# A change to a kernel

A Trainium2 kernel in raw Bass. Each change is traced through the code before it is run; then its result is given, and at the end why.

## The inputs

From the reference program:

~~~python
kernel_name = 'mk_metaformer_d2_conv_nhwc768_r2_f59fe3'
~~~

The reference program's inputs, by name, type and shape:

~~~text
x: float32 [1, 32, 32, 384]
L0_conv_qkv_w: float32 [1152, 384]
L0_conv_qkv_b: float32 [1152]
L0_conv_proj_w: float32 [384, 384]
L0_conv_proj_b: float32 [384]
L0_ffn_gate_w: float32 [8, 384]
L0_ffn_gate_b: float32 [8]
L0_ffn_w_fc: float32 [8, 1536, 384]
L0_ffn_b_fc: float32 [8, 1536]
L0_ffn_w_proj: float32 [8, 384, 1536]
L0_ffn_b_proj: float32 [8, 384]
L1_conv_wq: float32 [384, 384]
L1_conv_bq: float32 [384]
L1_conv_wk: float32 [384, 384]
L1_conv_bk: float32 [384]
L1_conv_wv: float32 [384, 384]
L1_conv_bv: float32 [384]
L1_conv_wo: float32 [384, 384]
L1_conv_bo: float32 [384]
L1_conv_attn_biases: float32 [12, 2]
L1_conv_ln1_g: float32 [384]
L1_conv_ln1_b: float32 [384]
L1_conv_ln3_g: float32 [384]
L1_conv_ln3_b: float32 [384]
L1_conv_w1: float32 [384, 1536]
L1_conv_b1: float32 [1536]
L1_conv_w2: float32 [1536, 384]
L1_conv_b2: float32 [384]
L1_ffn_gate_w: float32 [384, 6]
L1_ffn_gate_b: float32 [6]
L1_ffn_w1: float32 [6, 384, 1536]
L1_ffn_b1: float32 [6, 1536]
L1_ffn_w2: float32 [6, 1536, 384]
L1_ffn_b2: float32 [6, 384]
~~~

## The kernel

This version passes the check below. Parts that the changes do not touch are left out, as marked.

~~~python
from contextlib import ExitStack
from itertools import groupby
import numpy as np
import concourse.bass as bass
from concourse import mybir
F32 = mybir.dt.float32
F32R = mybir.dt.float32r
BF16 = mybir.dt.bfloat16
U32 = mybir.dt.uint32
I32 = mybir.dt.int32
ALU = mybir.AluOpType
ACT = mybir.ActivationFunctionType
AX = mybir.AxisListType
P = 128
T = 1024
C = 384
META = 4
W = C + META
F = 1536
NT = T // P
NC_ = C // P
NF = F // P
H = 12
D = C // H
HPC = P // D
SCALE = float(D) ** -0.5
HALF = 512
NH = T // HALF
S = 32
V = P // S
ROPE = 8
E0, E1 = 8, 6
EM = 8
# ... lines 34 to 37 left out
NARROW = 256
TILES = EM + TOP * T // NARROW
MOST = T // NARROW
ROWS = TILES + MOST + 2
REGION = T + NARROW
SLOTS = -(-(EM * REGION + WIDE) // T) * T
HALVES = 2
TH = NT // HALVES
QT = T // NARROW
H_RING = 3
HELD = 4 * C
STEPS = 9
QUARTER = 256
NQ = T // QUARTER
HEADS = (0, 4, 8, 1, 2, 3, 5, 6, 7, 9, 10, 11)
DONE_AT = (5, 8, 11)
POOL_HEADS = 2
ROW_DMAS = 4 * (HPC - 1) - (POOL_HEADS - 1)
GROUP = 4
# ... lines 57 to 71 stand in the diff
def maxima_order():
    order = []
    for h in range(H):
        for t in range(NT):
            for half in range(NH):
                order.append(("tile", h, t, half))
            if h and t == NEG - 1:
                order.append(("turn", h - 1, 0, 0))
    order.append(("turn", H - 1, 0, 0))
    return order
# ... lines 82 to 88 stand in the diff
    def sem(name):
        return ctx.enter_context(nc.semaphore(name))
    grouped = [nc.dram_tensor(f"grouped{n}", (SLOTS, W), F32, kind="Internal").ap() for n in range(2)]
    residual = [nc.dram_tensor("residual0", (T + P, C), F32, kind="Internal").ap(), out]
    LN_PE = {0: 0, 1: NT, 3: 2 * NT, 4: 3 * NT, 5: 4 * NT}
# ... lines 94 to 105 left out
    with ExitStack() as turned:
        xT = sb("xT", [P, NC_, T], F32, turned)
# ... lines 108 to 110 left out
    xT_lo = sb("xT_lo", [P, NC_, T], F32R)
    xn = sb("xn", [P, XN_RING, C])
    held = xn[:, :, :].rearrange("p r c -> p (r c)")
    def h_tile(f, n_own):
        at = f % (HELD // n_own) * n_own
        return held[:, at:at + n_own]
# ... lines 117 to 138 left out
    attT = xT
    with ExitStack() as att:
        q_stack = sb("q_stack", [P, H, T], F32R, att)
        k_stack = sb("k_stack", [P, H, T], F32R, att)
        v_tok = sb("v_tok", [P, NT, C], F32, att)
        b_o = sb("b_o", [P, C], F32, att)
        ones_v = sb("ones_v", [P, D], F32, att)
        neg_max = sb("neg_max", [P, H, NT], F32, att)
        row_max = sb("row_max", [P, H, NT, NH], F32, att)
        variate = sb("variate", [P, 12, H], F32, att)
        key_of = sb("key_of", [P, P], BF16, att)
        bias_of = sb("bias_of", [P, H, P], BF16, att)
        trig = sb("trig", [P, 2, NT, ROPE], F32, att)
        shift = sb("shift", [NT, 2, P], F32R, att)
        with ExitStack() as early:
            w_qkv = sb("w_qkv", [P, NC_, 3 * C], F32, early)
            b_qkv = sb("b_qkv", [P, 3 * C], F32, early)
            stage = sb("stage", [P, 2, 4, NC_, QUARTER], F32R, early)
            qk_tok = sb("qk_tok", [P, 2 * C], F32, early)
# ... lines 158 to 164 stand in the diff
        w2 = sb("w2", [P, NF, C], F32, ff)
        w1_hi = sb("w1_hi", [P, NC_, F], F32R, ff)
        w1_lo = sb("w1_lo", [P, NC_, F], F32R, ff)
        w2_hi = sb("w2_hi", [P, NF, C], F32R, ff)
        w2_lo = sb("w2_lo", [P, NF, C], F32R, ff)
# ... lines 170 to 211 left out
        combT = sb("combT", [8, T], F32, ff)
    y_tile = x_res
    bank = ctx.enter_context(nc.psum_tensor("bank", [P, 8, HALF], F32))
    G = {}
    def named(name):
        if name not in G:
            G[name] = sem(name)
        return G[name]
# ... lines 220 to 227 stand in the diff
    block = ctx.enter_context(nc.Block())
    @block.sync
    def _(sp):
        def load(name, dst, src):
            sp.dma_start(dst, src).then_inc(named(name), 16)
            loads[name] = loads.get(name, 0) + 16
        def attention_weights(n, pre):
            load(f"{pre}w", w_qkv[:, :, :], a[f"{pre}qkv"].rearrange("(c p) n -> p c n", p=P))
            load(f"{pre}w", b_qkv[:, :], a[f"{pre}bqkv"].partition_broadcast(P))
            load(f"{pre}bias_o", b_o[:, :], a[f"{pre}bo"].partition_broadcast(P))
        def stacks(n, pre):
            sp.wait_ge(named("ones_c"), 1)
            sp.dma_start(k_stack[ROW_MAX:ROW_MAX + 1, :, :].rearrange("p h (t q) -> p (h t) q", t=NT).bitcast(F32),
                         ones[0:H * NT, :]).then_inc(named(f"{pre}ones_row"), 16)
            for qr in range(NQ):
                sp.wait_ge(*since(n, "lo", 2 * (qr + 1)))
                tok = slice(qr * QUARTER, (qr + 1) * QUARTER)
                for j in range(HPC):
                    done = named(f"{pre}stack{qr % 2}" if j else f"{pre}first{qr % 2}")
                    by_pool = j < POOL_HEADS
                    for stack, block_at, kind in ((q_stack, 1, 1), (q_stack, 2, 0), (k_stack, 2, 3),
                                                  (k_stack, 1, 2))[:3 if by_pool else 4]:
                        sp.dma_start(stack[D * block_at:D * block_at + D, j:H:HPC, tok].bitcast(F32),
                                     stage[D * j:D * j + D, qr % 2, kind, :, :].bitcast(F32)).then_inc(done, 16)
            for i in range(2):
                sp.wait_ge(named(f"{pre}first{i}"), 16 * 3 * NQ // 2)
                sp.wait_ge(named(f"{pre}stack{i}"), 16 * ROW_DMAS * NQ // 2)
# ... lines 255 to 264 stand in the diff
            sp.dma_start(w1[:, :, :], w1_src.rearrange("(c p) n -> p c n", p=P)).then_inc(named(f"{pre}w1_in"), 16)
            if index:
                sp.wait_ge(named(f"{pre}w2_lo"), NG * index)
            sp.dma_start(w2[:, :, :], w2_src.rearrange("(c p) n -> p c n", p=P)).then_inc(named(f"{pre}w2_in"), 16)
        def later_experts(n, pre, n_e):
            src1 = a[f"{pre}w1"].rearrange("e k n -> (e k) n")
            src2 = a[f"{pre}w2"].rearrange("e k n -> (e k) n")
            sp.wait_ge(named("plan"), n + 1)
            for r in range(1, n_e):
                lane = sp.value_load(plan[0:1, 3, r:r + 1], min_val=0, max_val=n_e - 1)
                weights(n, pre, n + r, src1[bass.ds(lane * C, C), :], src2[bass.ds(lane * F, F), :])
        def put_residual(n, pre):
            for half in range(NH):
                of_half = slice(half * NT // NH, (half + 1) * NT // NH)
                sp.wait_ge(named("b2_add"), NT * n + (half + 1) * NT // NH)
                sp.dma_start(residual[n][half * HALF:half * HALF + HALF, :].rearrange("(t p) c -> p t c", p=P),
                             x_res[:, of_half, :]).then_inc(named(f"{pre}put"), 16)
            sp.dma_start(residual[n][T:T + P, :], x_res[:, 0, :]).then_inc(named(f"{pre}put"), 16)
        for half in range(2):
# ... lines 284 to 291 left out
        sp.wait_ge(*since(0, "pv", H * NT))
        sp.wait_ge(*since(0, "den_mm", PAIRS))
        weights(0, "l0", 0, a["l0w1"][0], a["l0w2"][0])
        sp.wait_ge(*since(0, "proj_add", NT))
# ... lines 296 to 299 left out
        sp.wait_ge(named("all_out"), 1)
        for q in range(NT // 2):
            sp.dma_start(x_res[:, 2 * q:2 * q + 2, :],
# ... lines 303 to 308 left out
        sp.wait_ge(*since(1, "pv", H * NT))
        sp.wait_ge(*since(1, "den_mm", PAIRS))
        weights(1, "l1", 0, a["mlp_w1"], a["mlp_w2"])
        sp.wait_ge(*since(1, "proj_add", NT))
# ... lines 313 to 315 left out
        sp.wait_ge(named("ff_add"), NT)
# ... lines 317 to 319 left out
        sp.wait_ge(named("all_out"), 2)
    TABLES = 8
    CONST = 16 * 5
    CLEARED = 16 * 2 * (SLOTS // T)
    FFC = [32, 64, 80]
    def variate_tables(pool):
        done = named("vt")
        n = [0]
        def step(ins):
            n[0] += 1
            ins.then_inc(done, 1)
            pool.wait_ge(done, n[0])
# ... lines 332 to 345 left out
        own = variate[:, 8, :]
# ... lines 347 to 360 left out
        for h in range(H):
            pool.tensor_scalar(bias_of[:, h, :], key_of[:, :], own[:, h:h + 1], None,
                               ALU.mult).then_inc(named("bias_of"), 1)
    def tables(pool):
        done = named("tables")
        pool.memset(tri[:, :], 0.0).then_inc(done, 1)
        pool.wait_ge(done, 1)
        pool.affine_select(out=tri[:, :], in_=tri[:, :], compare_op=ALU.is_ge, fill=1.0, base=0,
                           pattern=[[-1, P]], channel_multiplier=1).then_inc(done, 1)
        pool.memset(ones_b[:, :], 1.0).then_inc(done, 1)
        pool.iota(tile_no[:, :], pattern=[[1, ROWS]], base=0, channel_multiplier=0,
                  allow_small_or_imprecise_dtypes=True).then_inc(done, 1)
        pool.memset(rows[:, :, :], 0.0).then_inc(done, 1)
        pool.memset(nothing[:, :, :], 0.0).then_inc(done, 1)
        pool.iota(nobody[:, :], pattern=[[0, 1]], base=T + 1, channel_multiplier=1,
                  allow_small_or_imprecise_dtypes=True).then_inc(done, 1)
        rank_tables(pool)
        pool.iota(lanes[:, :], pattern=[[1, EM]], base=0, channel_multiplier=0,
                  allow_small_or_imprecise_dtypes=True).then_inc(done, 1)
        pool.wait_ge(done, TABLES)
# ... lines 381 to 386 left out
    def rank_tables(pool):
        done, n = named("ranked"), 0
        for k in range(2):
            pool.iota(ranked[:, k, 0, 1:EM], pattern=[[-1, EM - 1]], base=EM - 2, channel_multiplier=0,
                      allow_small_or_imprecise_dtypes=True).then_inc(done, 1)
            pool.memset(ranked[:, k, 0, 0:1], 2.0e6).then_inc(done, 1)
            n += 2
            for value, of in runs(RANK_N[k]):
                pool.memset(ranked[:, k, 1, of], float(value)).then_inc(done, 1)
                pool.memset(ranked[:, k, 2, of], float(-(-value // P))).then_inc(done, 1)
                n += 2
                for j in range(MOST):
                    pool.memset(ranked[:, k, 3 + j, of], float(value * (j or -1))).then_inc(done, 1)
                    n += 1
        pool.wait_ge(done, n)
    def clear(pool, i):
        for to in grouped:
            pool.dma_start(to[:, :].rearrange("(p i t) c -> p i (t c)", p=P, t=NT)[:, i],
                           rows[:, :, :].rearrange("p t c -> p (t c)")).then_inc(named("cleared"), 16)
    def exchange(pool, n, pre, n_e):
        for half in range(HALVES):
# ... lines 408 to 414 left out
        y_sb, y_out, step = named(f"{pre}y_sb"), named(f"{pre}y_out"), named(f"{pre}whose")
# ... lines 416 to 419 left out
        pool.iota(tokens_out[:, 0:1], pattern=[[0, 1]], base=T, channel_multiplier=1).then_inc(named("dummies"), 1)
# ... lines 421 to 430 left out
        for r in range(n_e):
# ... lines 432 to 436 left out
            with pool.Fori(0, n_tiles) as i:
                g = first + i
                gb = first_block + i * blocks
                for f in range(NF):
                    pool.wait_ge(named(f"{pre}h_hi"), g * NF + (f + 1))
                    pool.tensor_tensor(h_lo[:, f, 0:n_own], h_tile(f, n_own),
                                       h_hi[:, f, 0:n_own].bitcast(F32), ALU.subtract).then_inc(named(f"{pre}h_lo"), 1)
# ... lines 444 to 454 left out
                pool.tensor_tensor(same[:, :], same[:, :], whose[:, :, 3], ALU.mult).then_inc(step, 1)
                pool.tensor_scalar(absent[:, :], absent[:, :], nobody[:, 0:1], -1.0, ALU.mult, ALU.add).then_inc(step, 1)
# ... lines 457 to 464 left out
                for b in range(blocks):
                    own = min(P, n_own - b * P)
# ... lines 467 to 469 left out
                    pool.indirect_dma_start(residual[n][:, :],
                                            bass.IndirectOffsetOnAxis(ap=tokens_out[0:own, b:b + 1], axis=0),
                                            y_tile[0:own, b, :], None, compute_op=ALU.add).then_inc(y_out, 16)
# ... lines 473 to 476 left out
        pool.wait_ge(y_out, (first_block + of_last * -(-RANK_N[n][n_e - 1] // P)) * 16 + PUT)
        pool.wait_ge(named(f"{pre}turn"), first_block + of_last * -(-RANK_N[n][n_e - 1] // P) + 1)
        pool.tensor_tensor(turn_of[:, :], same[:, :], gate[:, :], ALU.add).then_inc(named("all_out"), 1)
    def low_by_pool(pool, pre, index):
# ... lines 481 to 488 stand in the diff
            for j in range(POOL_HEADS):
                ins = pool.tensor_copy(k_stack[D:2 * D, j:H:HPC, t * P:(t + 1) * P],
                                       stage[D * j:D * j + D, t // 2 % 2, 2, :,
# ... lines 492 to 497 stand in the diff
                clear(pool, g // (NT // 2) - 1)
            pool.wait_ge(*since(n, "exp", 2 * g + 2))
            if g >= PAIR_RING:
# ... lines 501 to 506 stand in the diff
        pool.wait_ge(named("id0"), 1)
        pool.affine_select(out=ident[:, :], in_=ident[:, :], compare_op=ALU.not_equal, fill=1.0, base=0,
                           pattern=[[-1, P]], channel_multiplier=1).then_inc(named("ident"), 1)
        pool.memset(ones[:, :], 1.0).then_inc(named("ones_c"), 1)
        pool.wait_ge(named("ident"), 1)
        pool.wait_ge(named("ones_c"), 1)
        for n, pre in enumerate(("l0", "l1")):
            if n:
                pool.wait_ge(named("all_out"), 1)
            pool.memset(ones_v[:, :], 1.0).then_inc(named("ones"), 1)
            if n:
                variate_tables(pool)
                pool.wait_ge(named("bias_of"), H)
# ... lines 520 to 524 left out
            if not n:
                tables(pool)
            middle_rows(pool, n)
            acc = flat if n else x_res
            pool.wait_ge(named(f"{pre}bias_o"), 16)
# ... lines 530 to 536 stand in the diff
                    tok = slice(t * P, (t + 1) * P)
                    pool.wait_ge(named("xT"), LN_PE[4] + t + 1)
                    pool.tensor_copy(rows_hi[:, t, 0:C].rearrange("p (c q) -> p c q", c=NC_),
                                     xT[:, :, tok]).then_inc(named("xT_hi"), 1)
                low_by_pool(pool, pre, 1)
            else:
# ... lines 543 to 545 left out
                pool.wait_ge(*since(n, "proj_add", NT))
# ... lines 547 to 552 left out
    def _(dve):
        chain = [0]
        def step(ins):
            chain[0] += 1
            ins.then_inc(named("dve_chain"), 1)
            dve.wait_ge(named("dve_chain"), chain[0])
# ... lines 559 to 561 left out
        def root(k, variance, eps, half=None):
            of = slice(0, NT) if half is None else slice(half * NT // 2, (half + 1) * NT // 2)
            dve.tensor_scalar(var_eps[:, of], variance[:, of], eps, None, ALU.add).then_inc(named("var"), 1)
            dve.wait_ge(named("std"), ROOTS[k] + (half or 0) + 1)
            step(dve.reciprocal(rstd0[:, of], std[:, of]))
            step(dve.tensor_tensor(newton[:, of], rstd0[:, of], rstd0[:, of], ALU.mult))
            step(dve.tensor_tensor(newton[:, of], newton[:, of], var_eps[:, of], ALU.mult))
            step(dve.tensor_scalar(newton[:, of], newton[:, of], -0.5, 1.5, ALU.mult, ALU.add))
            step(dve.tensor_tensor(rstd[:, of], newton[:, of], rstd0[:, of], ALU.mult))
        def normalize_twice(eps, eps_then):
# ... lines 572 to 574 left out
            step(dve.tensor_tensor(newton[:, :], rstd[:, :], rstd[:, :], ALU.mult))
            step(dve.tensor_tensor(newton[:, :], newton[:, :], bn_mv[:, :, 1], ALU.mult))
            step(dve.tensor_copy(rstd0[:, :], newton[:, :]))
            root(3, rstd0[:, :], eps_then)
            step(dve.tensor_tensor(newton[:, :], rstd[:, :], rstd_both[:, :], ALU.mult))
            for t in range(NT):
                if t >= XN_RING:
                    dve.wait_ge(named("ln_tr"), LN_PE[3] + t - XN_RING + 1)
                dve.tensor_scalar(xn[:, t % XN_RING, :], x_res[:, t, :], bn_mv[:, t, 0:1], newton[:, t:t + 1],
                                  ALU.subtract, ALU.mult).then_inc(named("xn"), 1)
            for t in range(NT):
                dve.tensor_scalar(flat[:, t, :], x_res[:, t, :], bn_mv[:, t, 0:1], rstd_both[:, t:t + 1],
                                  ALU.subtract, ALU.mult).then_inc(named("flat"), 1)
        def normalize(k, src, eps, dst=None, half=None):
# ... lines 589 to 591 left out
            for t in tiles_of:
# ... lines 593 to 596 left out
                to = dst[:, t, :] if dst is not None else xn[:, t % XN_RING, :]
                dve.tensor_scalar(to, src[:, t, :], bn_mv[:, t, 0:1], rstd[:, t:t + 1],
                                  ALU.subtract, ALU.mult).then_inc(named("xn"), 1)
        def qkv(n, pre):
# ... lines 601 to 603 left out
            for t in range(NT + 1):
# ... lines 605 to 616 left out
                if t:
# ... lines 618 to 622 left out
                    for i in range(2):
                        tok = slice(P * (u % 2), P * (u % 2) + P)
                        ins = dve.tensor_tensor(stage[:, u // 2 % 2, 2 * i + 1, :, tok],
                                                bank[:, 6 + i, 0:C].rearrange("p (c q) -> p c q", c=NC_),
                                                stage[:, u // 2 % 2, 2 * i, :, tok].bitcast(F32), ALU.subtract)
                    ins.then_inc(named("lo"), 1)
                if t < NT:
                    dve.wait_ge(*since(n, "v_mm", t + 1))
                    dve.tensor_tensor(v_tok[:, t, :], bank[:, b + 2, 0:C], b_qkv[:, 2 * C:3 * C],
                                      ALU.add).then_inc(named("v"), 1)
        def rope(t):
            cos = trig[:, 0, t, :].unsqueeze(1).to_broadcast([P, H, ROPE])
            sin = trig[:, 1, t, :].unsqueeze(1).to_broadcast([P, H, ROPE])
            for i in range(2):
                qk = qk_tok[:, C * i:C * i + C].rearrange("p (h d) -> p h d", h=H)
                x1, x2 = qk[:, :, 0:ROPE], qk[:, :, D // 2:D // 2 + ROPE]
                dve.tensor_tensor(rot[:, 0], x1, cos, ALU.mult)
                dve.tensor_tensor(rot[:, 1], x2, sin, ALU.mult)
                dve.tensor_tensor(rot[:, 2], x2, cos, ALU.mult)
                step(dve.tensor_tensor(rot[:, 3], x1, sin, ALU.mult))
                dve.tensor_tensor(x1, rot[:, 0], rot[:, 1], ALU.subtract)
# ... lines 644 to 647 left out
        def attention(n, pre):
            order = maxima_order()
            at = [0]
            def maxima(count):
                for _ in range(count):
                    if at[0] == len(order):
                        return
# ... lines 655 to 661 stand in the diff
                            dve.tensor_reduce(neg_max[:, h, :], row_max[:, h, :, :], AX.X, ALU.max,
                                              negate=True).then_inc(named("neg"), 1)
# ... lines 664 to 689 stand in the diff
                dve.wait_ge(*since(n, "bo", NT))
                dve.tensor_tensor(acc[:, t, :], acc[:, t, :], bank[:, t % 4, 0:C],
                                  ALU.add).then_inc(named("proj_add"), 1)
                dve.wait_ge(*since(n, "proj_add", t + 1))
                if n:
# ... lines 695 to 699 left out
        def gating(k, n_e, half):
            of = slice(TH * half, TH * half + TH)
            if half == 0:
# ... lines 703 to 706 left out
                step(dve.tensor_scalar(region[:, :], lanes[:, :], float(REGION), None, ALU.mult))
# ... lines 708 to 717 left out
            dve.tensor_tensor(gates[:, 0, of], top[:, of, 1], top[:, of, 0], ALU.subtract).then_inc(named("gap"), 1)
# ... lines 719 to 725 left out
        def slots(k, n_e, half):
            of = slice(TH * half, TH * half + TH)
# ... lines 728 to 733 left out
            for j in range(TOP):
                ins = dve.tensor_tensor(picked[:, j, of], pick[:, j, of], place[:, of, :], ALU.mult)
            step(ins)
            step(dve.tensor_reduce(slot_f[:, :, of], picked[:, :, of, :], AX.X, ALU.add))
# ... lines 738 to 740 left out
            step(dve.reciprocal(gates[:, 3, of], gates[:, 2, of]))
            step(dve.tensor_tensor(gates[:, 2, of], gates[:, 1, of], gates[:, 3, of], ALU.mult))
            dve.tensor_copy(row_second[:, of], gates[:, 2, of])
            dve.tensor_tensor(row_excess[:, of], gates[:, 3, of], gates[:, 2, of],
                              ALU.subtract).then_inc(named("slots"), 1)
        def planning(k, n_e):
# ... lines 747 to 750 left out
            step(dve.scalar_tensor_tensor(out=key[:, :], in0=by_lane[:, 0, :], scalar=float(EM),
                                          in1=ranked[:, k, 0, :], op0=ALU.mult, op1=ALU.add))
            step(dve.tensor_tensor(beats[:, :, :], key[:, :].unsqueeze(1).to_broadcast(square),
                                   key[:, :].unsqueeze(2).to_broadcast(square), ALU.is_gt))
            step(dve.tensor_reduce(rank[:, :], beats[:, :, :], AX.X, ALU.add))
# ... lines 756 to 786 left out
        def output_bias(k):
            for j, gate in ((0, 3), (1, 2)):
                to = comb if j else comb2
# ... lines 790 to 800 left out
        def high_weights(pre, index):
            dve.wait_ge(named(f"{pre}w1_in"), 16 * index + 16)
            for i in range(NG):
                own = slice(F // NG * i, F // NG * (i + 1))
                dve.tensor_copy(w1_hi[:, :, own], w1[:, :, own]).then_inc(named(f"{pre}w1_hi"), 1)
                low_weights(pre, index, False, i)
        def low_weights(pre, index, second, only=None):
            for i in range(NG) if only is None else (only,):
                if second:
                    own = slice(GROUP * i, GROUP * i + GROUP)
                    dve.wait_ge(named(f"{pre}w2_hi"), NG * index + i + 1)
                    dve.tensor_tensor(w2_lo[:, own, :], w2[:, own, :], w2_hi[:, own, :].bitcast(F32),
                                      ALU.subtract).then_inc(named(f"{pre}w2_lo"), 1)
                else:
                    own = slice(F // NG * i, F // NG * (i + 1))
                    dve.wait_ge(named(f"{pre}w1_hi"), NG * index + i + 1)
                    dve.tensor_tensor(w1_lo[:, :, own], w1[:, :, own], w1_hi[:, :, own].bitcast(F32),
                                      ALU.subtract).then_inc(named(f"{pre}w1_lo"), 1)
        def experts(k, pre, n_e):
            def rows_low(g):
                for b in range(NB):
                    own = slice(b * P, b * P + P)
                    dve.wait_ge(named(f"{pre}x_hi"), NB * g + (b + 1))
                    dve.tensor_tensor(xt_lo[:, :, own], bank[:, 3 + b, 0:C].rearrange("p (c q) -> p c q", c=NC_),
                                      xt_hi[:, :, own].bitcast(F32), ALU.subtract).then_inc(named(f"{pre}x_lo"), 1)
# ... lines 826 to 828 left out
            for r in range(n_e):
# ... lines 830 to 834 left out
                if r + 1 < n_e:
                    high_weights(pre, k + r + 1)
                    for i in range(NG):
# ... lines 838 to 843 left out
                        own = slice(GROUP * i, GROUP * i + GROUP)
                        dve.tensor_copy(w2_hi[:, own, :], w2[:, own, :]).then_inc(named(f"{pre}w2_hi"), 1)
# ... lines 846 to 850 left out
        def mlp(normalize_half):
            for t in range(NT):
                tok = slice(t * P, (t + 1) * P)
                dve.wait_ge(named("xT_hi"), t + 1)
                dve.tensor_tensor(xT_lo[:, :, tok], xT[:, :, tok],
                                  rows_hi[:, t, 0:C].rearrange("p (c q) -> p c q", c=NC_).bitcast(F32),
                                  ALU.subtract).then_inc(named("xT_low"), 1)
            low_weights("l1", 0, True)
            for q in range(QT):
                for f in range(NF):
                    at = NF * q + f
                    dve.wait_ge(named("hT_hi"), at + 1)
                    dve.tensor_tensor(h_lo[:, f, 0:NARROW], h_tile(f, NARROW),
                                      h_hi[:, f, 0:NARROW].bitcast(F32), ALU.subtract).then_inc(named("hT_low"), 1)
# ... lines 865 to 882 left out
        for half in range(2):
# ... lines 884 to 899 left out
    def _(act):
        preloads = [0]
        def root(k, half=None):
            of = slice(0, NT) if half is None else slice(half * NT // 2, (half + 1) * NT // 2)
            act.wait_ge(named("var"), ROOTS[k] + (half or 0) + 1)
            act.activation(std[:, of], var_eps[:, of], ACT.Sqrt).then_inc(named("std"), 1)
        def to_xT(k, aff=None, between=None, then=None):
# ... lines 907 to 912 left out
            for t in range(NT):
# ... lines 914 to 918 left out
                tok = slice(t * P, (t + 1) * P)
                at = TURN_BANK[t] if k in (0, 3) else t % 4
                if aff is None:
                    ins = act.activation(xT[:, :, tok], bank[:, at, 0:C].rearrange("p (c q) -> p c q", c=NC_),
                                         ACT.Copy)
                else:
                    for c in range(NC_):
                        ins = act.activation(xT[:, c, tok], bank[:, at, c * P:(c + 1) * P], ACT.Identity,
                                             scale=affine[:, aff, 0, c:c + 1], bias=affine[:, aff, 1, c:c + 1])
                ins.then_inc(named("xT"), 1)
        def high_halves(n, pre):
            for t in range(NT):
# ... lines 931 to 936 left out
                for i in range(2):
                    ins = act.activation(stage[:, t // 2 % 2, 2 * i, :, P * (t % 2):P * (t % 2) + P],
                                         bank[:, 6 + i, 0:C].rearrange("p (c q) -> p c q", c=NC_), ACT.Copy)
                ins.then_inc(named("hi"), 1)
                act.wait_ge(*since(n, "hi", t + 1))
                for j in range(HPC):
                    for stack, kind in ((q_stack, 0), (k_stack, 2)):
                        ins = act.activation(stack[0:D, j:H:HPC, t * P:(t + 1) * P],
                                             stage[D * j:D * j + D, t // 2 % 2, kind, :,
                                                   P * (t % 2):P * (t % 2) + P].bitcast(F32), ACT.Copy)
# ... lines 947 to 959 stand in the diff
                act.wait_ge(*since(n, "st", u + 1))
                if u >= P_RING:
                    act.wait_ge(*since(n, "pv", u - P_RING + 1))
                    act.wait_ge(*since(n, "pair", min((u - P_RING) // 2 + 1, PAIRS)))
# ... lines 964 to 978 stand in the diff
            act.wait_ge(named("preload"), preloads[0])
        def high_weights(pre, index, second):
            for i in range(NG):
                if i == 0:
                    act.wait_ge(named(f"{pre}w2_in" if second else f"{pre}w1_in"), 16 * index + 16)
                if second:
                    own = slice(GROUP * i, GROUP * i + GROUP)
                    act.activation(w2_hi[:, own, :], w2[:, own, :], ACT.Copy).then_inc(named(f"{pre}w2_hi"), 1)
                else:
                    own = slice(F // NG * i, F // NG * (i + 1))
                    act.activation(w1_hi[:, :, own], w1[:, :, own], ACT.Copy).then_inc(named(f"{pre}w1_hi"), 1)
        def mlp_gelu():
            act.wait_ge(named("ffc"), FFC[1])
            for q in range(QT):
                for f in range(NF):
                    at = NF * q + f
                    act.wait_ge(named("ff_h"), at + 1)
                    if at >= HELD // NARROW:
                        act.wait_ge(named("hT_low"), at - HELD // NARROW + 1)
                    act.activation(h_tile(f, NARROW), bank[:, f % H_RING, 0:NARROW], ACT.Gelu,
                                   bias=b1[:, E0 + E1, f:f + 1]).then_inc(named("ff_g"), 1)
                    act.wait_ge(named("ff_g"), at + 1)
                    act.activation(h_hi[:, f, 0:NARROW], h_tile(f, NARROW),
                                   ACT.Copy).then_inc(named("hT_hi"), 1)
        def experts(k, pre, n_e, func, row):
            def rows_high(g):
                for b in range(NB):
                    own = slice(b * P, b * P + P)
                    act.wait_ge(named(f"{pre}x_tr"), NB * g + (b + 1))
                    act.activation(xt_hi[:, :, own], bank[:, 3 + b, 0:C].rearrange("p (c q) -> p c q", c=NC_),
                                   ACT.Copy).then_inc(named(f"{pre}x_hi"), 1)
            def gelus(g, n_own, lane):
                for f in range(NF):
# ... lines 1012 to 1017 left out
                    act.activation(h_hi[:, f, 0:n_own], h_tile(f, n_own),
                                   ACT.Copy).then_inc(named(f"{pre}h_hi"), 1)
# ... lines 1020 to 1022 left out
            for r in range(n_e):
# ... lines 1024 to 1029 left out
                with act.Fori(0, n_tiles) as i:
# ... lines 1031 to 1036 left out
                    for b in range(blocks):
                        own = min(P, n_own - b * P)
                        act.wait_ge(named(f"{pre}y_mm"), gb + (b + 1))
                        act.activation(y_tile[0:own, b, :], bank[0:own, 6 + b % 2, 0:C], ACT.Copy,
                                       scale=gate[0:own, b:b + 1]).then_inc(named(f"{pre}y_sb"), 1)
# ... lines 1042 to 1068 left out
    def _(pe):
        def transposes(k, after=None):
# ... lines 1071 to 1084 left out
        def gate_scores(n, k, n_e, t):
# ... lines 1086 to 1088 left out
            at = t % TH * EM
# ... lines 1090 to 1093 left out
        def positions(n, half):
            pe.wait_ge(named("routed"), HALVES * n + half + 1)
            to = bank[:, 6 + half, 0:TH * EM].rearrange("p (t e) -> p t e", t=TH)
# ... lines 1097 to 1119 left out
        def qkv(n, pre, k):
# ... lines 1121 to 1132 left out
            def product(t, i):
                for c in range(NC_):
                    ins = pe.matmul(bank[:, 3 * (t % 2) + i, 0:C], xT[:, c, t * P:(t + 1) * P],
                                    w_qkv[:, c, C * i:C * i + C], start=(c == 0), stop=(c == NC_ - 1))
                return ins
            for t in range(NT + 1):
                if t < NT:
# ... lines 1140 to 1143 left out
                    product(t, 0)
                    product(t, 1).then_inc(named("qk_mm"), 1)
# ... lines 1146 to 1160 left out
                if t < NT:
                    product(t, 2).then_inc(named("v_mm"), 1)
# ... lines 1163 to 1166 left out
        def attention(n, pre):
            order = maxima_order()
            at = [0]
# ... lines 1170 to 1174 left out
            pe.wait_ge(named(f"{pre}ones_row"), 16)
            if n:
                pe.wait_ge(named("bias_of"), H)
            def maxima(count):
                for _ in range(count):
# ... lines 1180 to 1192 stand in the diff
                        if h == NC_ and t == 0 and half == 0:
                            for i in range(2):
                                pe.wait_ge(named(f"{pre}stack{i}"), 16 * ROW_DMAS * NQ // 2)
                            for by in ("act_rows", "pool_rows"):
                                pe.wait_ge(*since(n, by, 2 * NT))
                        own = t // (HALF // P)
                        diag = n and half == own
                        ins = pe.matmul(bank[:, to, :], q_stack[0:ROW_MAX, head, tok],
                                        k_stack[0:ROW_MAX, head, half * HALF:half * HALF + HALF],
                                        start=True, stop=not diag)
                        if diag:
                            o = t * P - own * HALF
                            ins = pe.matmul(bank[:, to, o:o + P], bias_of[:, head, :], key_of[:, :],
                                            start=False, stop=True)
                    else:
                        pe.wait_ge(*since(n, "neg", h + 1))
                        ins = pe.transpose(bank[0:NT, to, 0:P], neg_max[:, h, :], ident[:, :])
                    ins.then_inc(named("mx_mm"), 1)
                    at[0] += 1
# ... lines 1212 to 1227 stand in the diff
            def denominators(g):
# ... lines 1229 to 1235 stand in the diff
            maxima(LEAD)
            def transposed_scores(u):
                h, kt = divmod(u, NT)
                head = HEADS[h]
                if kt == 0:
                    pe.wait_ge(named(f"{pre}shifted{h % 2}"), 16 * (h // 2 + 1))
# ... lines 1242 to 1244 left out
                own = kt // (HALF // P)
                for half in range(NH):
                    diag = n and half == own
                    ins = pe.matmul(bank[:, b + half, :], k_stack[0:ROW_MAX + 1, head, kt * P:(kt + 1) * P],
                                    q_stack[0:ROW_MAX + 1, head, half * HALF:half * HALF + HALF],
                                    start=True, stop=not diag)
                    if diag:
                        o = kt * P - own * HALF
                        ins = pe.matmul(bank[:, b + half, o:o + P], key_of[:, :], bias_of[:, head, :],
                                        start=False, stop=True)
                ins.then_inc(named("st"), 1)
            for u in range(0, H * NT, 2):
                maxima(1)
                transposed_scores(u)
# ... lines 1259 to 1284 stand in the diff
            for t in range(NT):
                if t >= 2:
                    pe.wait_ge(named("combT"), NT * k + t - 1)
                pe.transpose(bank[0:EM, 4 + t % 2, 0:P], comb[:, t, :], ident[:, :]).then_inc(named("comb_tr"), 1)
            for t in range(NT):
# ... lines 1290 to 1295 left out
        def experts(k, pre, n_e):
# ... lines 1297 to 1305 left out
            for r in range(n_e):
# ... lines 1307 to 1311 left out
                with pe.Fori(0, n_tiles) as i:
# ... lines 1313 to 1315 left out
                    for f in range(NF):
                        if f % (NF // NG) == 0:
                            pe.wait_ge(named(f"{pre}w1_lo"), NG * (k + r) + f // (NF // NG) + 1)
# ... lines 1319 to 1321 left out
                        for w_part, x_part in ((w1_lo, xt_hi), (w1_hi, xt_lo), (w1_hi, xt_hi)):
# ... lines 1323 to 1343 left out
        def mlp():
            def hidden(q):
                pe.wait_ge(named("xT_low"), NT // QT * (q + 1))
                tok = slice(q * NARROW, (q + 1) * NARROW)
# ... lines 1348 to 1380 left out
        gates_by_halves(0, 1, E0, lambda t: pe.wait_ge(*since(0, "proj_add", t + 5)))
# ... lines 1382 to 1386 left out
        transposes(4, lambda t: pe.wait_ge(*since(1, "proj_add", t + 5)))
# ... lines 1388 to 1391 left out
def kernel(**inputs):
# ... lines 1393 to 1399 left out
    pair = np.arange(ROPE, dtype=np.float32)
# ... lines 1401 to 1428 left out
~~~

## The check

Each version is built for the chip and then run in the instruction-level simulator with its race detector on. The run must end, and the outputs must be finite and agree with the reference within bounds. A version can fail by a data race, a semaphore race, a deadlock, NaN or inf, wrong values, a read of memory that it has not written, or a refusal by the build. The simulator fills memory that was never written with NaN and refuses most reads of bytes that still belong to an earlier tile.

## Change 1, to the kernel above

~~~diff
--- before.py
+++ after.py
@@ -57,15 +57,18 @@
 NG = NF // GROUP
 ROW_MAX = 96
 XN_RING = 4
-P_RING = 4
+P_RING = 6
 PAIR_RING = 2
 PART = T // HPC
-EVACS = 2 * HPC
+ACC = 7
+MOVES = 16 * HPC
 PAIRS = H * NT // 2 - 1
-LEAD = 28
+LEAD = 24
+M_RING = 3
+LAG = 4
 TURN_BANK = (6, 7, 3, 4, 5, 6, 7, 6)
 TURN_AFTER = {5: 1, 6: 2, 7: 6}
-NEG = 2
+NEG = 1
 def build(nc, a, out):
     with ExitStack() as ctx:
         program(nc, a, out, ctx)
@@ -82,7 +85,7 @@
 def maxima_at(u):
     return NH + (u % NT == 0)
 def scores_at(u):
-    return 2 + 2 * (u % 2)
+    return M_RING + 2 * (u % 2)
 def program(nc, a, out, ctx):
     def sb(name, shape, dt=F32, where=ctx):
         return where.enter_context(nc.sbuf_tensor(name, shape, dt))
@@ -158,7 +161,8 @@
             rot = sb("rot", [P, 4, H, ROPE], F32, early)
         probs = sb("probs", [P, P_RING, T], F32, att)
         pairs = sb("pairs", [P, PAIR_RING, T], F32, att)
-        den = sb("den", [P, NC_, T], F32, att)
+        acc_sb = sb("acc_sb", [P, 2, 2 * PART], F32, att)
+        att_q = sb("att_q", [P, 2, PART], F32, att)
         w_o = sb("w_o", [P, NC_, C], F32, att)
     with ExitStack() as ff:
         w1 = sb("w1", [P, NC_, F], F32, ff)
@@ -220,8 +224,8 @@
     EACH = {"qk_mm": NT, "qk": NT, "qk_tr": NT, "hi": NT, "lo": NT, "v_mm": NT, "v": NT,
             "act_rows": 2 * NT, "pool_rows": POOL_HEADS * NT,
             "mx_mm": H * (NH * NT + 1), "mx_read": H * NH * NT, "neg": H, "shift": H, "st": H * NT, "exp": H * NT,
-            "pv": H * NT, "pair": PAIRS, "den_mm": PAIRS, "acc_copy": EVACS * H,
-            "att": NC_ * NT, "proj": NT, "proj_add": NT, "bo": NT}
+            "pv": H * NT, "pair": PAIRS, "den_mm": PAIRS, "acc_copy": H,
+            "rec": 2 * H, "norm": H, "proj": NT, "proj_add": NT, "bo": NT}
     def since(n, name, value):
         return named(name), n * EACH[name] + value
     loads = {}
@@ -255,10 +259,18 @@
             for by in ("act_rows", "pool_rows"):
                 sp.wait_ge(*since(n, by, 2 * NT))
             load("w_o", w_o[:, :, :], a[f"{pre}wo"].rearrange("(c p) n -> p c n", p=P))
-            for h in range(H):
-                sp.wait_ge(*since(n, "shift", h + 1))
-                sp.dma_start(q_stack[ROW_MAX:ROW_MAX + 1, HEADS[h], :].rearrange("p (t q) -> p t q", t=NT).bitcast(F32),
-                             shift[:, h % 2, :].bitcast(F32)).then_inc(named(f"{pre}shifted{h % 2}"), 16)
+            for h in range(H + 2):
+                if h < H:
+                    sp.wait_ge(*since(n, "shift", h + 1))
+                    sp.dma_start(q_stack[ROW_MAX:ROW_MAX + 1, HEADS[h], :].rearrange("p (t q) -> p t q", t=NT).bitcast(F32),
+                                 shift[:, h % 2, :].bitcast(F32)).then_inc(named(f"{pre}shifted{h % 2}"), 16)
+                if h >= 2:
+                    done = h - 2
+                    c, j = divmod(HEADS[done], HPC)
+                    sp.wait_ge(*since(n, "norm", done + 1))
+                    for part in range(HPC):
+                        sp.dma_start(attT[D * j:D * j + D, c, part * PART:part * PART + PART],
+                                     att_q[D * part:D * part + D, done % 2, :]).then_inc(named(f"moved{done % 2}"), 16)
         def weights(n, pre, index, w1_src, w2_src):
             if index:
                 sp.wait_ge(named(f"{pre}w1_lo"), NG * index)
@@ -481,8 +493,9 @@
         for i in range(NG):
             own = slice(F // NG * i, F // NG * (i + 1))
             pool.wait_ge(named(f"{pre}w1_hi"), NG * index + i + 1)
-            pool.tensor_tensor(w1_lo[:, :, own], w1[:, :, own], w1_hi[:, :, own].bitcast(F32),
-                               ALU.subtract).then_inc(named(f"{pre}w1_lo"), 1)
+            for c in range(NC_):
+                ins = pool.tensor_tensor(w1_lo[:, c, own], w1[:, c, own], w1_hi[:, c, own].bitcast(F32), ALU.subtract)
+            ins.then_inc(named(f"{pre}w1_lo"), 1)
     def middle_rows(pool, n):
         for t in range(NT):
             pool.wait_ge(*since(n, "hi", t + 1))
@@ -492,6 +505,14 @@
                                              P * (t % 2):P * (t % 2) + P].bitcast(F32))
                 ins.then_inc(named("pool_rows"), 1)
         pool.wait_ge(*since(n, "pool_rows", POOL_HEADS * NT))
+    def scale_values(pool, n, h):
+        pool.wait_ge(*since(n, "rec", 2 * h + 2))
+        if h >= 2:
+            pool.wait_ge(named(f"moved{h % 2}"), MOVES * (n * H // 2 + h // 2))
+        elif n:
+            pool.wait_ge(named(f"moved{h % 2}"), MOVES * H // 2)
+        pool.tensor_tensor(att_q[:, h % 2, :], acc_sb[:, h % 2, 0:PART], acc_sb[:, h % 2, PART:2 * PART],
+                           ALU.mult).then_inc(named("norm"), 1)
     def sum_pairs(pool, n):
         for g in range(PAIRS):
             if not n and g and g % (NT // 2) == 0 and g // (NT // 2) <= SLOTS // T:
@@ -501,6 +522,9 @@
                 pool.wait_ge(*since(n, "den_mm", g - PAIR_RING + 1))
             pool.tensor_tensor(pairs[:, g % PAIR_RING, :], probs[:, 2 * g % P_RING, :],
                                probs[:, (2 * g + 1) % P_RING, :], ALU.add).then_inc(named("pair"), 1)
+            if g >= 7 and (g - 7) % (NT // 2) == 0:
+                scale_values(pool, n, (g - 7) // (NT // 2))
+        scale_values(pool, n, H - 1)
     @block.gpsimd
     def _(pool):
         pool.memset(ident[:, :], 0.0).then_inc(named("id0"), 1)
@@ -530,7 +554,6 @@
             for t in range(NT):
                 pool.tensor_tensor(acc[:, t, :], acc[:, t, :], b_o[:, :], ALU.add).then_inc(named("bo"), 1)
             sum_pairs(pool, n)
-            pool.wait_ge(*since(n, "att", NC_ * NT))
             low_by_pool(pool, pre, 0)
             if n:
                 for t in range(NT):
@@ -655,7 +678,7 @@
                     kind, h, t, half = order[at[0]]
                     dve.wait_ge(*since(n, "mx_mm", at[0] + 1))
                     if kind == "tile":
-                        dve.tensor_reduce(row_max[:, h, t, half:half + 1], bank[:, at[0] % 2, :], AX.X,
+                        dve.tensor_reduce(row_max[:, h, t, half:half + 1], bank[:, at[0] % M_RING, :], AX.X,
                                           ALU.max).then_inc(named("mx_read"), 1)
                         if t == NT - 1 and half == NH - 1:
                             dve.wait_ge(*since(n, "mx_read", NH * NT * (h + 1)))
@@ -664,26 +687,24 @@
                     else:
                         if h >= 2:
                             dve.wait_ge(named(f"{pre}shifted{h % 2}"), 16 * (h // 2))
-                        dve.tensor_copy(shift[:, h % 2, :], bank[0:NT, at[0] % 2, 0:P]).then_inc(named("shift"), 1)
+                        dve.tensor_copy(shift[:, h % 2, :], bank[0:NT, at[0] % M_RING, 0:P]).then_inc(named("shift"), 1)
                     at[0] += 1
-            def divide(c, t):
-                tok = slice(t * P, (t + 1) * P)
-                step(dve.reciprocal(den[:, c, tok], den[:, c, tok]))
-                dve.tensor_tensor(attT[:, c, tok], attT[:, c, tok], den[:, c, tok],
-                                  ALU.mult).then_inc(named("att"), 1)
+            def invert(h, i):
+                own = slice(PART + i * PART // 2, PART + (i + 1) * PART // 2)
+                dve.wait_ge(*since(n, "acc_copy", h + 1))
+                dve.reciprocal(acc_sb[:, h % 2, own], acc_sb[:, h % 2, own]).then_inc(named("rec"), 1)
             maxima(LEAD)
-            divided = 0
-            for u in range(H * NT):
-                maxima(maxima_at(u))
-                c, t = divmod(divided, NT)
-                if c < NC_ - 1 and u >= NT * (DONE_AT[c] + 1) + 8 + 2 * t:
-                    dve.wait_ge(*since(n, "acc_copy", EVACS * (DONE_AT[c] + 1)))
-                    divide(c, t)
-                    divided += 1
-            maxima(len(order))
-            dve.wait_ge(*since(n, "acc_copy", EVACS * H))
-            for at_end in range(divided, NC_ * NT):
-                divide(*divmod(at_end, NT))
+            for g in range(H * NT // 2):
+                count = maxima_at(2 * g) + maxima_at(2 * g + 1)
+                due = g >= 6 and (g - 6) % (NT // 2) == 0
+                maxima(2)
+                if due:
+                    invert((g - 6) // (NT // 2), 0)
+                maxima(count - 2)
+                if due:
+                    invert((g - 6) // (NT // 2), 1)
+            for i in range(2):
+                invert(H - 1, i)
         def project(n, pre, acc, normalize_half):
             for t in range(NT):
                 dve.wait_ge(*since(n, "proj", t + 1))
@@ -947,13 +968,12 @@
                     if j in (0, HPC - 1):
                         ins.then_inc(named("act_rows"), 1)
         def softmax(n, pre):
-            def keep(h, i):
-                part, sums = divmod(i, 2)
-                c, j = divmod(HEADS[h], HPC)
-                to = den if sums else attT
-                act.activation(to[D * j:D * j + D, c, part * PART:part * PART + PART],
-                               bank[D * part:D * part + D, 6 + h % 2, sums * PART:sums * PART + PART],
-                               ACT.Copy).then_inc(named("acc_copy"), 1)
+            def keep(h):
+                act.wait_ge(*since(n, "pv", NT * (h + 1)))
+                act.wait_ge(*since(n, "den_mm", min(NT // 2 * (h + 1), PAIRS)))
+                if h >= 2:
+                    act.wait_ge(*since(n, "norm", h - 1))
+                act.activation(acc_sb[:, h % 2, :], bank[:, ACC, :], ACT.Copy).then_inc(named("acc_copy"), 1)
             act.wait_ge(*since(n, "v_mm", NT))
             for u in range(H * NT):
                 h, kt = divmod(u, NT)
@@ -964,15 +984,9 @@
                 b = scores_at(u)
                 act.activation(probs[:, u % P_RING, :], bank[:, b:b + 2, :].rearrange("p a b -> p (a b)"), ACT.Exp,
                                scale=SCALE).then_inc(named("exp"), 1)
-                if h and 3 <= kt < 7:
-                    act.wait_ge(*since(n, "pv", NT * h))
-                    act.wait_ge(*since(n, "den_mm", NT // 2 * h))
-                    keep(h - 1, 2 * (kt - 3))
-                    keep(h - 1, 2 * (kt - 3) + 1)
-            act.wait_ge(*since(n, "pv", NT * H))
-            act.wait_ge(*since(n, "den_mm", PAIRS))
-            for i in range(EVACS):
-                keep(H - 1, i)
+                if u >= NT + LAG - 1 and kt == LAG - 1:
+                    keep(h - 1)
+            keep(H - 1)
         def preload(func):
             act.activation(idle[:, :], ident[0:1, 0:1], func).then_inc(named("preload"), 1)
             preloads[0] += 1
@@ -1180,13 +1194,13 @@
                     if at[0] == len(order):
                         return
                     kind, h, t, half = order[at[0]]
-                    if at[0] >= 2:
-                        was, h2, t2, half2 = order[at[0] - 2]
+                    if at[0] >= M_RING:
+                        was, h2, t2, half2 = order[at[0] - M_RING]
                         if was == "tile":
                             pe.wait_ge(*since(n, "mx_read", NH * (NT * h2 + t2) + half2 + 1))
                         else:
                             pe.wait_ge(*since(n, "shift", h2 + 1))
-                    to = at[0] % 2
+                    to = at[0] % M_RING
                     tok = slice(t * P, (t + 1) * P)
                     head = HEADS[h]
                     if kind == "tile":
@@ -1212,16 +1226,16 @@
             def values(u):
                 h, kt = divmod(u, NT)
                 pe.wait_ge(*since(n, "exp", u + 1))
-                if kt == 0 and h >= 2:
-                    pe.wait_ge(*since(n, "acc_copy", EVACS * (h - 1)))
+                if kt == 0 and h:
+                    pe.wait_ge(*since(n, "acc_copy", h))
                 head = HEADS[h]
                 for j in range(HPC):
-                    ins = pe.matmul(bank[D * j:D * j + D, 6 + h % 2, 0:PART], v_tok[:, kt, D * head:D * head + D],
+                    ins = pe.matmul(bank[D * j:D * j + D, ACC, 0:PART], v_tok[:, kt, D * head:D * head + D],
                                     probs[:, u % P_RING, PART * j:PART * j + PART],
                                     start=(kt == 0), stop=(kt == NT - 1), skip_group_check=True)
                 if u >= 2 * PAIRS:
                     for j in range(HPC):
-                        ins = pe.matmul(bank[D * j:D * j + D, 6 + h % 2, PART:2 * PART], ones_v[:, :],
+                        ins = pe.matmul(bank[D * j:D * j + D, ACC, PART:2 * PART], ones_v[:, :],
                                         probs[:, u % P_RING, PART * j:PART * j + PART],
                                         start=False, stop=(kt == NT - 1), skip_group_check=True)
                 ins.then_inc(named("pv"), 1)
@@ -1229,7 +1243,7 @@
                 h, i = divmod(g, NT // 2)
                 pe.wait_ge(*since(n, "pair", g + 1))
                 for j in range(HPC):
-                    ins = pe.matmul(bank[D * j:D * j + D, 6 + h % 2, PART:2 * PART], ones_v[:, :],
+                    ins = pe.matmul(bank[D * j:D * j + D, ACC, PART:2 * PART], ones_v[:, :],
                                     pairs[:, g % PAIR_RING, PART * j:PART * j + PART],
                                     start=False, stop=(i == NT // 2 - 1), skip_group_check=True)
                 ins.then_inc(named("den_mm"), 1)
@@ -1259,26 +1273,35 @@
                 maxima(1)
                 transposed_scores(u + 1)
                 maxima(1)
-                if u:
-                    values(u - 2)
-                    values(u - 1)
-                if u >= 4:
-                    denominators(u // 2 - 2)
+                if u >= LAG:
+                    values(u - LAG)
+                    values(u - LAG + 1)
+                    denominators((u - LAG) // 2)
                 maxima(maxima_at(u) + maxima_at(u + 1) - 3)
+            values(H * NT - 4)
+            values(H * NT - 3)
+            denominators(PAIRS - 1)
             values(H * NT - 2)
-            denominators(PAIRS - 1)
             values(H * NT - 1)
         def project(n, pre):
             pe.wait_ge(named("w_o"), 16 * (n + 1))
             pe.wait_ge(*since(n, "exp", H * NT))
+            def product(t, c):
+                return pe.matmul(bank[:, t % 4, 0:C], attT[:, c, t * P:(t + 1) * P], w_o[:, c, :],
+                                 start=(c == 0), stop=(c == NC_ - 1))
+            for i in range(2):
+                pe.wait_ge(named(f"moved{i}"), MOVES * (n * H // 2 + (DONE_AT[NC_ - 2] + 2 - i) // 2))
+            for t in range(4):
+                for c in range(NC_ - 1):
+                    product(t, c)
+            for i in range(2):
+                pe.wait_ge(named(f"moved{i}"), MOVES * (n + 1) * H // 2)
             for t in range(NT):
-                pe.wait_ge(*since(n, "att", NT * (NC_ - 1) + t + 1))
                 if t >= 4:
                     pe.wait_ge(*since(n, "proj_add", t - 3))
-                for c in range(NC_):
-                    ins = pe.matmul(bank[:, t % 4, 0:C], attT[:, c, t * P:(t + 1) * P], w_o[:, c, :],
-                                    start=(c == 0), stop=(c == NC_ - 1))
-                ins.then_inc(named("proj"), 1)
+                    for c in range(NC_ - 1):
+                        product(t, c)
+                product(t, NC_ - 1).then_inc(named("proj"), 1)
         def output_bias(k, n_e, ffc):
             pe.wait_ge(named("comb"), k + 1)
             pe.wait_ge(named("ffc"), ffc)
~~~

### Trace

1. Hunks in order.
   - Constants: `P_RING` 6, `ACC = 7`, `MOVES = 16 * HPC` = 64, `LEAD` 24, `M_RING` 3, `LAG` 4, `NEG` 1. `PAIRS` stays 12*8/2-1 = 47.
   - `scores_at`: banks 3,4 or 5,6.
   - Buffers: `probs` grows to 6 slots, `den` is dropped, `acc_sb` and `att_q` are new.
   - `EACH`: `acc_copy` 12, `rec` 24, `norm` 12; `att` is gone.
   - SP: the `shifted` loop runs to H+2 and moves `att_q` to `attT` on `moved0/1`.
   - Pool: `w1_lo` in three pieces; `scale_values` inside and after `sum_pairs`; the `att` wait is removed.
   - DVE: maxima over three banks, `invert` in place of `divide`.
   - ACT: `keep` copies bank 7 whole.
   - PE: ring of 3, accumulator in bank 7, values lag by 4, `project` split in two.

2. Space. `q_stack` 49152, `k_stack` 49152, `v_tok` 12288, then 1536+128+384+768+576+256+3072+512+1024 give 118848 bytes before `early`. `early` adds 13824+4608+24576+3072+1536 = 47616, ending at 166464. The new tail is 24576+8192+4096+2048+4608 = 43520, ending at 162368. The peak remains that of `early`, so no space is lost.

3. Do the shifted addresses collide? `probs` slots 4 and 5 (135232 to 143424) now lie on the end of `b_qkv` and on `stage`. `w_o` (157760 to 162368) lies on the end of `stage` and the first 512 bytes of `qk_tok`. SP waits for all `first`, `stack`, `act_rows` and `pool_rows` before it loads `w_o` and before the first `shifted` DMA. The first `transposed_scores` waits on `shifted0`, so every exp follows all readers of `stage`. The `qk_tok` overlap rests on `hi` following the PE transposes, whose wait line is left out. The ff weights take 6*18432 = 110592 bytes, exactly `q_stack`, `k_stack` and `v_tok`, and do not touch `acc_sb`.

4. PSUM accumulation in bank 7. `values` at kt=0 has start=True, and denominators use start=False on columns 256:512. The Trainium skill's PSUM page says the start clears written bits for the whole bank in that quadrant. Each j has its own 32-partition quadrant. Head h issues values(8h), values(8h+1), then denominators(4h), so the first sum overwrites. The next head's start waits `acc_copy` h, and `keep` waits both `pv` and `den_mm`. No PE write meets the ACT read.

5. Maxima counts. There are 12*16+12 = 204 entries, with turn h at index 17h+18 for h<11. Before transposed_scores(8h), PE has issued 24+17h+1 = 17h+25, enough to include the turn. DVE handles 24 plus up to 204, so all are consumed. Banks go by index % 3 on both sides, and PE waits for the entry three back. This closes.

6. Could `invert` block PE? At g = 4h+6, DVE has read 24+17h+26+2 = 17h+52 entries, then waits `acc_copy` h+1. `keep(h)` runs after exp(8h+11) and needs values(8h+7) and denominators(4h+3), both in PE's pair u = 8h+10, where 17h+49 maxima have been issued. No cycle. `invert(h,1)` comes after 17h+54 reads. PE issues the 54th after denominators(4h+4), which needs only Pool pair 4h+4. No cycle there either.

7. Ring of six. exp(u) waits `pv` u-5 and pair (u-6)//2. values(u-6) is issued at pair u-2 for even u, ahead of need. After the loop come values(92), values(93), denominators(46), values(94), values(95). The last two add their own sums because u >= 94. Every pair 0..46 is summed once.

8. DVE `rec` trips: g = 6, 10, ..., 46 give heads 0..10, and the trailing loop gives head 11. That is 24 increments, as `EACH` states. ACT: `keep(h-1)` at u = 11, 19, ..., 91 gives heads 0..10, then `keep(H - 1)`, 12 in all.

9. Do Pool's `norm` trips match? The loop is `for g in range(PAIRS)`, g = 0..46, with `if g >= 7 and (g - 7) % (NT // 2) == 0`. First trips: g=7 head 0, g=11 head 1. Middle: g=27 head 5. Last: g=39 head 8, g=43 head 9. The next is g=47, which would be head 10, but the range stops at 46, and (46-7) % 4 = 3. After the loop stands only `scale_values(pool, n, H - 1)`, head 11. Head 10 is never scaled, so `norm` gets 10+1 = 11 increments in layer 0, against 12 in `EACH`.

10. Does anything before that stop earlier? `keep(11)` waits `norm` 10, met by heads 0..9. `scale_values(11)` waits `rec` 24, which is met, and `moved1` >= 64*5 = 320. SP's move for done=9 waits `norm` 10, so `moved1` reaches 320. The multiply for head 11 runs and `norm` becomes 11.

11. SP at h=12 (done=10): `sp.wait_ge(*since(n, "norm", done + 1))` wants 11. Head 11's increment meets it, and SP moves slot 0, which still holds head 8's product. `moved0` reaches 384. At h=13 (done=11) SP wants `norm` 12. The only further increments are in layer 1, after `low_by_pool(pool, pre, 0)`, which waits `l0w1_hi`. That needs `l0w1_in`, whose DMA is in `weights(0, ...)`, later on SP's own queue. SP never passes.

12. PE in `project` passes the first waits (320 on `moved0`, 256 on `moved1`), then waits `moved1` >= 64*12//2 = 384. It holds 320. `proj` is never incremented, and DVE waits on it. SP, Pool, ACT and PE are all stuck in layer 0.

13. Remaining places. A `moved` semaphore carries four DMAs per head, and the next head of that parity is issued only after a scale that waited for the full multiple of 64, so counts do not mix among heads 0..9. The DMA skill page's warning about in-flight DMAs sharing a semaphore is respected, since only full totals are awaited. For head 10 the DMA reads slot 0 with no later write beside it, so no race is seen. The early products in `project` use banks 0 to 3, whose maxima and exps have been read. Shapes of the moves are 32 by 256 on both sides.

14. Weighing. The stale head 8 data would give wrong values, but no output is reached. The missing twelfth `norm` is certain on every schedule and stops SP at done=11 in the first layer. The forecast is a hang.

Verdict before the run: it deadlocks (chance of passing: 3 in 100).

### Result

The version deadlocked.

~~~text
DeadlockException: Deadlock detected!
simulate(): machine quiescent with 64 timeline(s) still parked — deadlock:
  core 0 I-1016: parked on SemWait { wait: SyncWait { sync_type: semaphore, id: 166, ant_name: Some("l0w1_hi"), wait_mode: sem_ge_imm, wait_value: Some(1), wait_reg: None }, receive_overhead_ns: 35 }
  core 0 I-13750: parked on SemWait { wait: SyncWait { sync_type: semaphore, id: 120, ant_name: Some("moved1"), wait_mode: sem_ge_imm, wait_value: Some(384), wait_reg: None }, receive_overhead_ns: 29 }
[cut]
~~~

## Trying a fix

Step 9 finds the fault: head 10's multiply is missing. Steps 11 and 12 account for the printed part of the message: Pool parks on `l0w1_hi` at 1, and PE parks on `moved1` at 384. Pool must also call `scale_values` for head `H - 2`, before `H - 1`.

~~~diff
--- before.py
+++ after.py
@@ -525,4 +525,5 @@
             if g >= 7 and (g - 7) % (NT // 2) == 0:
                 scale_values(pool, n, (g - 7) // (NT // 2))
+        scale_values(pool, n, H - 2)
         scale_values(pool, n, H - 1)
     @block.gpsimd
~~~

Head 10 waits `rec` 22, given by the invert at g=46, and `moved0` 320 in layer 0 from five even heads. `norm` then reaches 12, both moves of the tail go out, and `moved1` reaches 384. ACT's last `keep` needs only `norm` 10, so no cycle appears. Space is unchanged. The remaining risk lies in what the hang hid: left-out ff tiles over `acc_sb` and `att_q`, and the second layer's counts. Chance of passing: 88 in 100.

The patched version passed the check.

The run confirms that head 10's missing multiply was the whole of the deadlock, and that the space and second-layer counts the forecast left open hold in the simulator; the patched version was not run on a chip. The patch cures the fault. It adds no wait beyond those in `scale_values` and gives up no part of the change.

## Why change 1 failed

The rule is semaphore arithmetic: the count that a wait asks for has to be reached by increments that do not themselves stand behind that wait. In layer 0 `since` adds nothing from `EACH`: SP's last wait asks for `norm` 12, one for each head, and the twelfth increment stands behind it. Before the change the tail of DVE's `attention`, `for at_end in range(divided, NC_ * NT)`, made up whatever the main loop had left, so `att` always came to its total. The new tail in `sum_pairs` names one head and makes up nothing. A chip would be harmed too, since the missing increment is missing there as well (not run).

The trace in hindsight. The forecast of a hang was right. Step 9 decided it by running the guard to g = 43 and counting 11; steps 10 to 12 carried the count to the parked waits. Recounted, one argument is incomplete: step 13's, that the warning about in-flight DMAs sharing a semaphore is respected. It argues only for heads 0 to 9: with head 10's scale missing, no wait on `moved0` for head 8's moves stands before head 10's moves, which follow head 11's scale and its wait on `moved1` instead. The patched version restores the wait on `moved0`. One gap stands beside it. Step 3 names the overlap with `b_qkv` but closes only `stage`; DVE's order and the first `shift` cover it. The `qk_tok` closure in step 3 and ACT's place in step 12 rested on left-out lines.

To carry over. When per-head work is folded into another loop at an offset, list the heads its guard reaches before the range ends, add those after it, and compare the total with the highest count that a wait asks for and, where later layers are offset by a per-layer constant, with that constant.
